# A change to a kernel

A Trainium2 kernel in Tile for eight cores. Each change is traced through the code before it is run; then its result is given, and at the end why.

## The reference

~~~python
import numpy as np
import jax
import jax.numpy as jnp
def _softmax(x, axis=-1):
    return jax.nn.softmax(x, axis=axis)
def _gelu(x):
    return jax.nn.gelu(x, approximate=True)
def _silu(x):
    return jax.nn.silu(x)
def _sigmoid(x):
    return jax.nn.sigmoid(x)
def _layernorm(x, axis=-1, eps=1e-05):
    m = jnp.mean(x, axis=axis, keepdims=True)
    v = jnp.var(x, axis=axis, keepdims=True)
    return (x - m) / jnp.sqrt(v + eps)
def _scatter_add(tgt, idx, src, axis=0):
    return tgt.at[idx].add(src)
def _segment_sum(src, seg, n):
    return jax.ops.segment_sum(src, seg, n)
kernel_name = 'mk_flamingo_gated_d1_seqx_r2_70709e'
def setup_float32(seed: int=0):
    np.random.seed(seed)
    _w = jnp.asarray
    def _rec_inputs():
        import jax
        import jax.numpy as jnp
        _rk = jax.random.key(0)
        x = -0.000125 + 0.9999 * jax.random.normal(jax.random.fold_in(_rk, 1), (2, 1024, 2048), jnp.float32)
        _lenS = 1024 - jax.random.randint(jax.random.fold_in(_rk, 7), (2,), 0, max(1, 1024 // 4) + 1, jnp.int32)
        _lenS2 = 2048 - jax.random.randint(jax.random.fold_in(_rk, 8), (2,), 0, max(1, 2048 // 4) + 1, jnp.int32)
        _ctx_4096P = jax.random.normal(jax.random.fold_in(_rk, 11), (2, 16, 2048), jnp.float32)
        _ctx_4096c = jax.random.dirichlet(jax.random.fold_in(_rk, 511), 0.3 * jnp.ones((16,), jnp.float32), (2, 2048))
        _ctx_4096t = jnp.einsum('bsk,bkd->bsd', _ctx_4096c, _ctx_4096P)
        _ctx_4096t = _ctx_4096t * jax.lax.rsqrt(jnp.mean(jnp.square(_ctx_4096t)) + 1e-12) * 0.953939
        ctx_4096 = -5.72187e-05 + 0.999849 * (_ctx_4096t + 0.3 * jax.random.normal(jax.random.fold_in(_rk, 611), (2, 2048, 2048), jnp.float32))
        _g = jax.random.normal(jax.random.fold_in(_rk, 9001), (2, 1), jnp.float32)
        _g = jnp.sign(_g) * jnp.maximum(jnp.abs(_g), 1.0) + (_g == 0) * 1.0
        g_xattn = _g[0]
        g_ffn = _g[1]
        return (x, ctx_4096, g_xattn, g_ffn)
    x, ctx_4096, g_xattn, g_ffn = _rec_inputs()
    def _L0_xattn_setup():
        import jax, jax.numpy as jnp
        import numpy as np
        QMIN = 0.0
        QMAX = 255.0
        def fake_quant(x, scale, zp):
            s = scale.reshape(())
            z = zp.reshape(())
            q = jnp.clip(jnp.round(x / s + z), QMIN, QMAX)
            return (q - z) * s
        key = jax.random.key(0)
        k1, k2 = jax.random.split(key)
        B, M, K, N = (4, 1024, 2048, 2048)
        x1 = jax.random.normal(k1, (B, M, K), dtype=jnp.float32)
        x2 = jax.random.normal(k2, (B, K, N), dtype=jnp.float32)
        x1_scale = jnp.full((1,), 8.0 / 255.0, dtype=jnp.float32)
        x1_zp = jnp.full((1,), 128.0, dtype=jnp.float32)
        x2_scale = jnp.full((1,), 8.0 / 255.0, dtype=jnp.float32)
        x2_zp = jnp.full((1,), 128.0, dtype=jnp.float32)
        return {'x1': x1, 'x2': x2, 'x1_scale': x1_scale, 'x1_zp': x1_zp, 'x2_scale': x2_scale, 'x2_zp': x2_zp}
    _L0_xattn_all = _L0_xattn_setup()
    _L0_xattn_in = {k: v for k, v in _L0_xattn_all.items() if k in ('x1_scale', 'x1_zp', 'x2_scale', 'x2_zp')}
    del _L0_xattn_all
    def _L0_ffn_setup():
        import jax, jax.numpy as jnp
        import numpy as np
        LORA_R = 16
        SCALE = 16.0 / np.sqrt(16.0)
        NUM_EXPERTS = 4
        TOP_K = 2
        IN_F = 2048
        OUT_F = 2048
        key = jax.random.key(0)
        k_x, k_a, k_b, k_r = jax.random.split(key, 4)
        x = jax.random.normal(k_x, (2, 1024, IN_F), dtype=jnp.float32)
        A = jax.random.normal(k_a, (NUM_EXPERTS, LORA_R, IN_F), dtype=jnp.float32) * (1.0 / np.sqrt(IN_F))
        B = jax.random.normal(k_b, (NUM_EXPERTS, OUT_F, LORA_R), dtype=jnp.float32) * 0.02
        Wr = jax.random.normal(k_r, (NUM_EXPERTS, IN_F), dtype=jnp.float32) * 0.02
        return {'x': x, 'A': A, 'B': B, 'Wr': Wr}
    _L0_ffn_all = _L0_ffn_setup()
    _L0_ffn_in = {k: v for k, v in _L0_ffn_all.items() if k in ('A', 'B', 'Wr')}
    del _L0_ffn_all
    return {'x': x, 'ctx_4096': ctx_4096, 'g_xattn': g_xattn, 'g_ffn': g_ffn, 'L0_xattn_x1_scale': _L0_xattn_in['x1_scale'], 'L0_xattn_x1_zp': _L0_xattn_in['x1_zp'], 'L0_xattn_x2_scale': _L0_xattn_in['x2_scale'], 'L0_xattn_x2_zp': _L0_xattn_in['x2_zp'], 'L0_ffn_A': _L0_ffn_in['A'], 'L0_ffn_B': _L0_ffn_in['B'], 'L0_ffn_Wr': _L0_ffn_in['Wr']}
def reference_float32(x, ctx_4096, g_xattn, g_ffn, L0_xattn_x1_scale, L0_xattn_x1_zp, L0_xattn_x2_scale, L0_xattn_x2_zp, L0_ffn_A, L0_ffn_B, L0_ffn_Wr):
    import jax
    import jax.numpy as jnp
    def _L0_xattn_ref(x1, x2, x1_scale, x1_zp, x2_scale, x2_zp):
        import jax, jax.numpy as jnp
        import numpy as np
        QMIN = 0.0
        QMAX = 255.0
        def fake_quant(x, scale, zp):
            s = scale.reshape(())
            z = zp.reshape(())
            q = jnp.clip(jnp.round(x / s + z), QMIN, QMAX)
            return (q - z) * s
        q1 = fake_quant(x1, x1_scale, x1_zp)
        q2 = fake_quant(x2, x2_scale, x2_zp)
        return jnp.matmul(q1, q2)
    def _L0_ffn_ref(x, A, B, Wr):
        import jax, jax.numpy as jnp
        import numpy as np
        LORA_R = 16
        SCALE = 16.0 / np.sqrt(16.0)
        NUM_EXPERTS = 4
        TOP_K = 2
        IN_F = 2048
        OUT_F = 2048
        orig_shape = x.shape
        flat = x.reshape(-1, orig_shape[-1])
        logits = flat @ Wr.T
        topk_vals, topk_idx = jax.lax.top_k(logits, TOP_K)
        T = flat.shape[0]
        neg_inf = jnp.finfo(logits.dtype).min
        sparse = jnp.full_like(logits, neg_inf)
        rows = jnp.arange(T)[:, None]
        sparse = sparse.at[rows, topk_idx].set(topk_vals)
        gates = jax.nn.softmax(sparse, axis=-1)
        mid = jnp.einsum('tf,erf->ter', flat, A)
        all_deltas = jnp.einsum('ter,eor->teo', mid, B) * SCALE
        delta = jnp.sum(gates[:, :, None] * all_deltas, axis=1)
        return delta.reshape(*orig_shape[:-1], -1)
    x = x + jnp.tanh(g_xattn[0]) * _L0_xattn_ref(_layernorm(x, axis=-1), ctx_4096, L0_xattn_x1_scale, L0_xattn_x1_zp, L0_xattn_x2_scale, L0_xattn_x2_zp)
    x = x + jnp.tanh(g_ffn[0]) * _L0_ffn_ref(_layernorm(x, axis=-1), L0_ffn_A, L0_ffn_B, L0_ffn_Wr)
    return x
_drawn_inputs = setup_float32
def setup_float32(seed=0):
    import zlib
    import numpy as np
    out = dict(_drawn_inputs(seed))
    spreads = {}
    factors = {'L0_ffn_A': 7.429, 'L0_ffn_B': 7.56, 'L0_ffn_Wr': 8.0}
    for name, (base, spread) in spreads.items():
        noise = np.random.default_rng([zlib.crc32(name.encode()), seed]).standard_normal(out[name].shape)
        drawn = base * np.exp(spread * noise) if base else spread * noise
        out[name] = jnp.asarray(drawn.astype(out[name].dtype))
    for name, factor in factors.items():
        out[name] = (out[name] * factor).astype(out[name].dtype)
    return out
def setup_inputs():
    return {k: jnp.asarray(v).astype(jnp.bfloat16) for k, v in setup_float32(0).items()}
def reference(**inputs):
    out = reference_float32(**{k: v.astype(jnp.float32) for k, v in inputs.items()})
    return jax.tree.map(lambda v: v.astype(jnp.bfloat16), out)
~~~

## The kernel

This version passes the check below.

~~~python
import contextlib
import concourse.bass as bass
import concourse.tile as tile
from concourse import mybir
from concourse.libnrt import ArmIdentity, get_dma_mask_from_physical
from concourse.masks import make_identity
BF = mybir.dt.bfloat16
F32 = mybir.dt.float32
U16 = mybir.dt.uint16
ALU = mybir.AluOpType
ACTF = mybir.ActivationFunctionType
ENG = mybir.EngineType
AX = mybir.AxisListType
NARM = 128
PA = {a.logical: a.pa for a in (ArmIdentity(k, n=NARM) for k in range(NARM))}
D = 2048
NT = 8
NS = 512
SSQ, MID, NEGM, POSM, LOG, PW = 0, 1, 65, 66, 67, 71
def mask_to(src, dst):
    return get_dma_mask_from_physical(PA[src].phys, PA[dst].phys)
def input_shard_spec():
    return {
        "x": ("core_a", None, None),
        "ctx_4096": ("core_a", None, ("core_b", "hbm")),
        "L0_ffn_B": (None, ("core_b", "hbm"), None),
    }
def kernel(tc, ins, outs):
    nc = tc.nc
    x, ctx = ins["x"], ins["ctx_4096"]
    A, Bm, Wr = ins["L0_ffn_A"], ins["L0_ffn_B"], ins["L0_ffn_Wr"]
    out = outs[0]
    groups = [list(range(8))]
    with contextlib.ExitStack() as st:
        cp = st.enter_context(tc.sbuf_pool(name="const", bufs=1))
        w2 = st.enter_context(tc.sbuf_pool(name="w2", bufs=2))
        w3 = st.enter_context(tc.sbuf_pool(name="w3", bufs=3))
        ps_a = st.enter_context(tc.psum_pool(name="psa", bufs=2))
        ps_d = st.enter_context(tc.psum_pool(name="psd", bufs=1))
        ps_q = st.enter_context(tc.psum_pool(name="psq", bufs=1))
        ps_t = st.enter_context(tc.psum_pool(name="pst", bufs=2))
        ps_s = st.enter_context(tc.psum_pool(name="pss", bufs=2))
        def T(name, shape, dt=F32):
            return cp.tile(shape, dt, name=name)
        st.enter_context(tc.manual_schedule(engines={ENG.PE, ENG.DVE, ENG.Activation, ENG.Pool, ENG.SP}))
        q1 = [T(f"q1_{t}", [128, 4, 4, 4, 32], BF) for t in range(NT)]
        rcv = [T(f"rcv{t}", [128, 4, PW]) for t in range(NT)]
        gath = [T(f"gath{t}", [128, 8, NS], BF) for t in range(NT)]
        cx = st.enter_context(tc.collective(replica_groups=groups, sems=3 * NT + 1,
                                            shared_outs=[b[:] for b in q1 + rcv + gath]))
        sc = T("sc", [1, 8], BF)
        xt = [T(f"xt{t}", [128, NS], BF) for t in range(2)] + [T(f"xtr{u}", [128, 2, NS], BF) for u in range(3)]
        cc = [T(f"cc{q}", [128, 4, NS], BF) for q in range(4)]
        xr = [T(f"xr{u}", [128, 2, NS], BF) for u in range(4)]
        wn = T("wn", [68, D], BF)
        ws = T("ws", [68, NS], BF)
        bn = T("bn", [128, 4, 4, 16], BF)
        own = x[0].rearrange("(t j r) (q c) -> j (r q) t c", j=4, r=32, q=4)
        cols = x[0].rearrange("(t p) c -> p t c", p=128)
        Af = A.rearrange("e r i -> (e r) i")
        ctxv = ctx[0].rearrange("(q i p) n -> q p i n", q=4, p=128)
        def xsrc(t):
            return xt[t][:] if t < 2 else xt[1 + t // 2][:, t % 2, :]
        def load_scalar(eng, i, k):
            eng.dma_start(sc[0:1, i:i + 1], ins[k][:].unsqueeze(0))
        def load_own(dst, lo, hi):
            for arm in tc.SwitchCoreId([ENG.SP], n=NARM):
                j = arm.logical % 4
                src = own[j, :, lo:hi, :] if hi - lo > 1 else own[j, :, lo, :]
                nc.sync.dma_start(dst[:], src)
        def load_res(u):
            for arm in tc.SwitchCoreId([ENG.SP], n=NARM):
                j = arm.logical % 4
                nc.sync.dma_start(xr[u][:], cols[:, 2 * u:2 * u + 2, j * NS:(j + 1) * NS])
        def load_ctx(q, h, after=None):
            d = nc.sync.dma_start(cc[q][:, 2 * h:2 * h + 2, :], ctxv[q][:, 2 * h:2 * h + 2, :])
            if after is not None:
                tc.add_manual_dep(d.ins, after.ins.name,
                                  mybir.DependencyInfo(mybir.DependencyClass.Sync, mybir.DependencyReason.DATA),
                                  reason="pacing")
        load_scalar(nc.scalar, 0, "L0_xattn_x1_scale")
        load_scalar(nc.scalar, 2, "L0_xattn_x1_zp")
        nc.scalar.preload_act_table_set("natural_log_exp_and_others")
        for arm in tc.SwitchCoreId([ENG.SP], n=NARM):
            for t in range(2):
                nc.sync.dma_start(xt[t][:], own[arm.logical % 4, :, t, :])
        load_ctx(0, 0)
        load_scalar(nc.sync, 1, "L0_xattn_x2_scale")
        load_scalar(nc.sync, 3, "L0_xattn_x2_zp")
        load_ctx(0, 1)
        load_ctx(1, 0)
        load_ctx(1, 1)
        load_own(xt[2], 2, 4)
        ident = T("ident", [128, 128], BF)
        make_identity(nc, ident[:])
        mk = T("mk", [128, 128])
        nc.gpsimd.memset(mk[:], 0.25)
        nc.gpsimd.affine_select(out=mk[:], in_=mk[:], compare_op=ALU.is_ge, fill=0.0, base=0,
                                pattern=[[-4, 32], [0, 4]], channel_multiplier=1)
        nc.gpsimd.affine_select(out=mk[:], in_=mk[:], compare_op=ALU.is_ge, fill=0.0, base=3,
                                pattern=[[4, 32], [0, 4]], channel_multiplier=-1)
        load_scalar(nc.gpsimd, 4, "g_xattn")
        load_scalar(nc.gpsimd, 5, "g_ffn")
        ones = T("ones", [1, 128], BF)
        nc.vector.memset(ones[:], 1.0)
        zz = T("zz", [128, NS], BF)
        nc.vector.memset(zz[:], 0.0)
        eps = T("eps", [128, 1])
        nc.vector.memset(eps[:], 1e-5)
        tots = [T(f"tot{t}", [128, PW + 4]) for t in range(NT)]
        for t in range(NT):
            nc.vector.memset(tots[t][:, PW:PW + 4], -3.0e38)
        wt = T("wt", [128, 4, 70], BF)
        nc.vector.memset(wt[:, :, 64:65], -1.0 / D)
        nc.vector.memset(wt[:, :, 65:66], 1.0 / D)
        scb = T("scb", [128, 8])
        inv = T("inv", [128, 2])
        z1, z2 = scb[:, 2:3], scb[:, 3:4]
        kx = T("kx", [128, 1])
        kf = T("kf", [128, 1])
        q2 = cc
        bt = T("bt", [64, NS], BF)
        sent, srcs = {}, []
        def group_send(sem, dst, pairs):
            for arm in tc.SwitchCoreId([ENG.Pool], n=NARM):
                me = arm.logical
                grp = me - me % 4
                peers = range(grp, grp + 4)
                mask = min((mask_to(me, p) for p in peers), key=lambda m: bin(m).count("1"))
                pieces = [([bass.Src(src)], [bass.Dst(to, rid=PA[p].rid, pnc=PA[p].pnc, write_sem=sem.sem) for p in peers])
                          for src, to in pairs(me % 4)]
                cx.remote_dma_fused([bass.RemoteDMATransfer(dma_engine_mask=mask, pieces=pieces)], local_sem=cx.sems[3 * NT])
                sent[me] = sent.get(me, 0) + bin(mask).count("1")
            cx.wait_inc(sem, 64, acquire=[dst[:]])
        def root_send(t, ot):
            sem = cx.sems[2 * NT + t]
            for arm in tc.SwitchCoreId([ENG.Pool, ENG.SP], n=NARM):
                me = arm.logical
                root = me - me % 8
                cx.remote_dma(gath[t][:, me % 8, :], ot[:], remote_sem=sem,
                              pid=PA[root].pnc, routing_id=PA[root].rid, dma_engine_mask=mask_to(me, root), local_sem=cx.sems[3 * NT])
                sent[me] = sent.get(me, 0) + bin(mask_to(me, root)).count("1")
                if t == NT - 1:
                    cx.wait_inc(cx.sems[3 * NT], sent[me], acquire_for_writing=[b[:] for b in srcs], block_collective=True)
                if me == root:
                    total = sum(bin(mask_to(root + r, root)).count("1") for r in range(8))
                    cx.wait_inc(sem, total, acquire=[gath[t][:]])
                    for b in range(2):
                        nc.sync.dma_start(out[b, t * 128:(t + 1) * 128, :],
                                          gath[t][:, b * 4:(b + 1) * 4, :].rearrange("p r c -> p (r c)"))
        dum = ps_d.tile([128, NS], F32, name="dl")
        def warm(n):
            for _ in range(n):
                nc.tensor.matmul(dum[:], zz[:, 0:128], zz[:], start=True, stop=True)
        prep = {}
        def prep_stats(ts):
            n = len(ts)
            u = ts[0]
            mv = T(f"mv{u}", [128, n, 2])
            for i, t in enumerate(ts):
                s6 = T(f"bs{t}", [128, 6])
                nc.vector.bn_stats(s6[:], xsrc(t))
                nc.vector.bn_aggr(mv[:, i, :], s6[:])
            sq = T(f"psq{u}", [128, n])
            nc.vector.tensor_tensor(sq[:], mv[:, :, 0], mv[:, :, 0], ALU.mult)
            nc.vector.tensor_tensor(mv[:, :, 1], mv[:, :, 1], sq[:], ALU.add)
            pst = ps_s.tile([128, 128], F32, name="small")
            nc.tensor.matmul(pst[:, 0:2 * n], mk[:], mv[:].rearrange("p a b -> p (a b)"), start=True, stop=True)
            prep[u] = pst
        def prep_var(ts):
            n = len(ts)
            u = ts[0]
            pm = prep[u][:, 0:2 * n].rearrange("p (a b) -> p a b", b=2)
            nm = T(f"pm{u}", [128, n])
            nc.vector.tensor_scalar(nm[:], pm[:, :, 0], -1.0, None, ALU.mult)
            m2 = T(f"pm2{u}", [128, n])
            nc.vector.tensor_tensor(m2[:], nm[:], nm[:], ALU.mult)
            v = T(f"pv{u}", [128, n])
            nc.vector.tensor_tensor(v[:], pm[:, :, 1], m2[:], ALU.subtract)
            nc.vector.tensor_scalar(v[:], v[:], 0.0, None, ALU.max)
            lv = T(f"plv{u}", [128, n])
            nc.scalar.activation(lv[:], v[:], ACTF.Ln, bias=eps[:])
            rs = T(f"prs{u}", [128, n])
            nc.scalar.activation(rs[:], lv[:], ACTF.Exp, scale=-0.5)
            prep[u] = (nm, rs)
        def prep_affine(ts):
            n = len(ts)
            u = ts[0]
            nm, rs = prep[u]
            qa = T(f"qa{u}", [128, n])
            nc.vector.tensor_scalar(qa[:], rs[:], inv[:, 0:1], None, ALU.mult)
            qb = T(f"qb{u}", [128, n])
            for i, t in enumerate(ts):
                nc.vector.tensor_scalar(qb[:, i:i + 1], qa[:, i:i + 1], nm[:, i:i + 1], z1, ALU.mult, ALU.add)
                prep["ab", t] = qa[:, i:i + 1], qb[:, i:i + 1]
        def prep_send(t):
            qa, qb = prep["ab", t]
            xu = w2.tile([128, NS], U16, name="xu")
            nc.vector.tensor_scalar(xu[:], xsrc(t), qa, qb, ALU.mult, ALU.add)
            xq = w2.tile([128, NS], BF, name="xq")
            nc.vector.tensor_scalar(xq[:], xu[:], 255.0, z1, ALU.min, ALU.subtract)
            tp = ps_q.tile([128, 4, 128], BF, name="tq")
            for i in range(4):
                nc.tensor.transpose(tp[:, i, :], xq[:, i * 128:(i + 1) * 128], ident[:])
            qu = T(f"qu{t}", [128, 4, 4, 32], BF)
            srcs.append(qu)
            done = nc.scalar.copy(qu[:].rearrange("p i q r -> p i r q"), tp[:].rearrange("p i (r q) -> p i r q", q=4))
            group_send(cx.sems[t], q1[t], lambda j: [(qu[:, i, q, :], q1[t][:, i, q, j, :])
                                                     for i in range(4) for q in range(4)])
            return done
        cus = {}
        def ctx_p1(q, h, eng):
            if h == 0:
                cus[q] = w2.tile([128, 4, NS], U16, name="cu")
            sl = slice(2 * h, 2 * h + 2)
            if eng == "act":
                nc.scalar.activation(cus[q][:, sl, :], cc[q][:, sl, :], ACTF.Identity, bias=z2, scale=inv[:, 1:2])
            else:
                nc.vector.tensor_scalar(cus[q][:, sl, :], cc[q][:, sl, :], inv[:, 1:2], z2, ALU.mult, ALU.add)
        def ctx_p2(q, h):
            sl = slice(2 * h, 2 * h + 2)
            nc.vector.tensor_scalar(q2[q][:, sl, :], cus[q][:, sl, :], 255.0, z2, ALU.min, ALU.subtract)
        acc, x2b, x2t, pays, gs = {}, {}, {}, {}, {}
        def main(t, q):
            if q == 0:
                acc[t] = ps_a.tile([128, NS], F32, name="at")
            for i in range(4):
                nc.tensor.matmul(acc[t][:], q1[t][:, i, q].rearrange("p j r -> p (j r)"), q2[q][:, i, :],
                                 start=(q == 0 and i == 0), stop=(q == 3 and i == 3))
        def s1(t):
            x2b[t] = w3.tile([128, NS], BF, name="x2b")
            nc.vector.scalar_tensor_tensor(x2b[t][:], acc[t][:], kx[:], xr[t // 2][:, t % 2, :], ALU.mult, ALU.add)
        def s2(t):
            pays[t] = T(f"pay{t}", [128, PW])
            srcs.append(pays[t])
            tp = ps_t.tile([128, 4, 128], BF, name="tp")
            for i in range(4):
                nc.tensor.transpose(tp[:, i, :], x2b[t][:, i * 128:(i + 1) * 128], ident[:])
            x2t[t] = w2.tile([128, 4, 128], BF, name="x2t")
            nc.scalar.copy(x2t[t][:], tp[:])
            sqj = w2.tile([128, NS], BF, name="sqj")
            nc.scalar.activation(sqj[:], x2b[t][:], ACTF.Square, scale=float(D) ** -0.5, accum_out=pays[t][:, SSQ:SSQ + 1])
        def s3(t):
            mp = ps_s.tile([128, 128], F32, name="small")
            for i in range(4):
                nc.tensor.matmul(mp[:, 0:70], x2t[t][:, i, :], wt[:, i, :], start=(i == 0), stop=(i == 3))
            nc.vector.tensor_copy(pays[t][:, 1:PW], mp[:, 0:70])
            group_send(cx.sems[NT + t], rcv[t], lambda j: [(pays[t][:], rcv[t][:, j, :])])
        def g1(t):
            y = tots[t]
            nc.vector.reduce_sum(y[:, 0:PW], rcv[t][:].rearrange("p s c -> p c s"), axis=AX.X)
            nv = T(f"nv{t}", [128, 1])
            nc.vector.tensor_scalar(nv[:], y[:, NEGM:NEGM + 1], y[:, POSM:POSM + 1], None, ALU.mult)
            nc.vector.tensor_scalar(nv[:], nv[:], y[:, SSQ:SSQ + 1], 0.0, ALU.add, ALU.max)
            lv = T(f"lv{t}", [128, 1])
            nc.scalar.activation(lv[:], nv[:], ACTF.Ln, bias=eps[:])
            rs = T(f"rs{t}", [128, 1])
            nc.scalar.activation(rs[:], lv[:], ACTF.Exp, scale=-0.5)
            m8 = T(f"m8{t}", [128, 8])
            nc.vector.max(m8[:], y[:, LOG:LOG + 8])
            dd = T(f"dd{t}", [128, 4])
            nc.vector.tensor_scalar(dd[:], y[:, LOG:LOG + 4], m8[:, 0:1], None, ALU.subtract)
            ex = T(f"ex{t}", [128, 4])
            nc.scalar.activation(ex[:], dd[:], ACTF.Exp, scale=rs[:])
            gs[t] = (m8, rs, ex)
        def g2(t):
            y = tots[t]
            m8, rs, ex = gs[t]
            ge = T(f"ge{t}", [128, 4])
            sg = T(f"sg{t}", [128, 1])
            nc.vector.scalar_tensor_tensor(ge[:], y[:, LOG:LOG + 4], m8[:, 1:2], ex[:], ALU.is_ge, ALU.mult, accum_out=sg[:])
            gm = T(f"gm{t}", [128, 4, 16], BF)
            nc.vector.tensor_tensor(gm[:], y[:, MID:MID + 64].rearrange("p (e r) -> p e r", e=4),
                                    ge[:].unsqueeze(2).to_broadcast([128, 4, 16]), ALU.mult)
            f = T(f"f{t}", [128, 1])
            nc.vector.reciprocal(f[:], sg[:])
            nc.vector.tensor_scalar(f[:], f[:], rs[:], kf[:], ALU.mult, ALU.mult)
            gs[t] = (gm, f)
        def s5(t):
            gm, f = gs[t]
            tp = ps_t.tile([128, 4, 128], BF, name="tp")
            nc.tensor.transpose(tp[0:64, 0, :], gm[:].rearrange("p e r -> p (e r)"), ident[:])
            gt = T(f"gt{t}", [64, 128], BF)
            nc.scalar.copy(gt[:], tp[0:64, 0, :])
            gs[t] = (gt, f)
        def s6(t):
            gt, f = gs[t]
            dl = ps_d.tile([128, NS], F32, name="dl")
            nc.tensor.matmul(dl[:], gt[:], bt[:], start=True, stop=True)
            ot = T(f"ot{t}", [128, NS], BF)
            srcs.append(ot)
            nc.vector.scalar_tensor_tensor(ot[:], dl[:], f[:], x2b[t][:], ALU.mult, ALU.add)
            root_send(t, ot)
        warm(8)
        scp = ps_s.tile([128, 128], F32, name="small")
        nc.tensor.matmul(scp[:, 0:4], ones[:], sc[:, 0:4], start=True, stop=True)
        def gates_scale():
            scg = ps_s.tile([128, 128], F32, name="small")
            nc.tensor.matmul(scg[:, 0:2], ones[:], sc[:, 4:6], start=True, stop=True)
            g = T("g", [128, 2])
            nc.vector.tensor_copy(g[:], scg[:, 0:2])
            ga = T("ga", [128, 2])
            nc.vector.scalar_tensor_tensor(ga[:], g[:], -1.0, g[:], ALU.mult, ALU.max)
            te = T("te", [128, 2])
            nc.scalar.activation(te[:], ga[:], ACTF.Exp, scale=-2.0)
            sgn = T("sgn", [128, 2])
            nc.vector.tensor_scalar(sgn[:], g[:], 0.0, 2.0, ALU.is_ge, ALU.mult)
            tn = T("tn", [128, 2])
            nc.vector.tensor_scalar(tn[:], te[:], -1.0, 1.0, ALU.mult, ALU.add)
            nc.vector.scalar_tensor_tensor(tn[:], sgn[:], -1.0, tn[:], ALU.add, ALU.mult)
            nc.vector.tensor_scalar(te[:], te[:], 1.0, None, ALU.add)
            nc.vector.reciprocal(te[:], te[:])
            nc.vector.tensor_tensor(tn[:], tn[:], te[:], ALU.mult)
            nc.vector.tensor_scalar(kx[:], tn[:, 0:1], scb[:, 0:1], scb[:, 1:2], ALU.mult, ALU.mult)
            nc.vector.tensor_scalar(kf[:], tn[:, 1:2], 4.0, None, ALU.mult)
        def weights():
            csum = T("csum", [68, 1])
            nc.scalar.activation(wn[:], wn[:], ACTF.Copy, scale=1.0 / D, accum_out=csum[:])
            wc = T("wc", [68, NS], BF)
            nc.vector.tensor_scalar(wc[:], ws[:], csum[:], None, ALU.subtract)
            tp = ps_t.tile([128, 4, 128], BF, name="tp")
            for i in range(4):
                nc.tensor.transpose(tp[:, i, 0:68], wc[:, i * 128:(i + 1) * 128], ident[0:68, 0:68])
            nc.vector.tensor_copy(wt[:, :, 0:64], tp[:, :, 0:64])
            nc.vector.tensor_copy(wt[:, :, 66:70], tp[:, :, 64:68])
        def expert_out():
            bnr = T("bnr", [128, 4, 4, 16], BF)
            nc.vector.tensor_copy(bnr[:].rearrange("p o e r -> p e o r"), bn[:])
            tp = ps_t.tile([128, 4, 128], BF, name="tp")
            for o in range(4):
                nc.tensor.transpose(tp[0:64, o, :], bnr[:, o, :, :].rearrange("p e r -> p (e r)"), ident[:])
            nc.scalar.copy(bt[:].rearrange("k (p o) -> k o p", o=4), tp[0:64, :, :])
        prep_stats([0, 1])
        nc.vector.tensor_copy(scb[:, 0:4], scp[:, 0:4])
        nc.vector.reciprocal(inv[:], scb[:, 0:2])
        warm(12)
        ctx_p1(0, 0, "dve")
        prep_var([0, 1])
        ctx_p2(0, 0)
        prep_affine([0, 1])
        d0 = prep_send(0)
        warm(2)
        d1 = prep_send(1)
        warm(5)
        ctx_p1(0, 1, "dve")
        ctx_p2(0, 1)
        for h in range(2):
            ctx_p1(1, h, "dve")
            ctx_p2(1, h)
        load_ctx(2, 0, d0)
        load_ctx(2, 1)
        load_ctx(3, 0, d1)
        load_ctx(3, 1)
        load_res(0)
        nc.sync.dma_start(wn[0:64, :], Af)
        nc.sync.dma_start(wn[64:68, :], Wr[:, :])
        for arm in tc.SwitchCoreId([ENG.SP], n=NARM):
            j = arm.logical % 4
            nc.sync.dma_start(ws[0:64, :], Af[:, j * NS:(j + 1) * NS])
            nc.sync.dma_start(ws[64:68, :], Wr[:, j * NS:(j + 1) * NS])
        load_own(xt[3], 4, 6)
        load_res(1)
        for e in range(4):
            nc.sync.dma_start(bn[:, e, :, :], Bm[e].rearrange("(p o) r -> p o r", p=128))
        load_own(xt[4], 6, 8)
        load_res(2)
        load_res(3)
        main(0, 0)
        main(1, 0)
        main(0, 1)
        main(1, 1)
        prep_stats([2, 3])
        ctx_p1(2, 0, "act")
        ctx_p1(2, 1, "dve")
        prep_var([2, 3])
        ctx_p2(2, 1)
        ctx_p2(2, 0)
        prep_affine([2, 3])
        prep_send(2)
        ctx_p1(3, 0, "act")
        ctx_p1(3, 1, "dve")
        ctx_p2(3, 1)
        ctx_p2(3, 0)
        main(0, 2)
        main(1, 2)
        prep_send(3)
        gates_scale()
        main(0, 3)
        main(1, 3)
        def body(t, fin):
            for k in range(4):
                if t < NT:
                    main(t, k)
                for fn, a in fin[k]:
                    fn(a) if a is not None else fn()
        body(2, [[(s1, 0), (s2, 0), (weights, None)],
                 [(s3, 0), (s1, 1), (s2, 1)],
                 [(s3, 1), (prep_stats, [4, 5, 6, 7]), (prep_var, [4, 5, 6, 7]), (prep_affine, [4, 5, 6, 7])],
                 [(g1, 0), (prep_send, 4), (g2, 0), (expert_out, None)]])
        body(3, [[(s5, 0), (g1, 1), (s1, 2), (s2, 2)],
                 [(s6, 0), (g2, 1), (s3, 2)],
                 [(s5, 1), (prep_send, 5)],
                 [(s6, 1)]])
        for t in range(4, NT + 2):
            a, b = [t - 1] if t <= NT else [], [t - 2]
            body(t, [[(f, i) for f, l in ((g1, b), (s1, a), (s2, a)) for i in l],
                     [(f, i) for f, l in ((g2, b), (s3, a)) for i in l],
                     [(s5, b[0])] + ([(prep_send, t + 2)] if t + 2 < NT else []),
                     [(s6, b[0])]])
~~~

## The check

Each version is built for the chip and then run in the instruction-level simulator with its race detector on. The run must end, and the outputs must be finite and agree with the reference within bounds. A version can fail by a data race, a semaphore race, a deadlock, NaN or inf, wrong values, a read of memory that it has not written, or a refusal by the build. The simulator fills memory that was never written with NaN and refuses most reads of bytes that still belong to an earlier tile. Tile gives a tile its slot at its first write; tiles of one tag take their slots in the order in which the code first writes them, while other ready work may be reordered; a deadlock over slots is found when the kernel is built.

## Change 1, to the kernel above

~~~diff
--- before.py
+++ after.py
@@ -205,8 +205,7 @@
             qu = T(f"qu{t}", [128, 4, 4, 32], BF)
             srcs.append(qu)
             done = nc.scalar.copy(qu[:].rearrange("p i q r -> p i r q"), tp[:].rearrange("p i (r q) -> p i r q", q=4))
-            group_send(cx.sems[t], q1[t], lambda j: [(qu[:, i, q, :], q1[t][:, i, q, j, :])
-                                                     for i in range(4) for q in range(4)])
+            group_send(cx.sems[t], q1[t], lambda j: [(qu[:].rearrange("p i q r -> p (i q r)"), q1[t][:].rearrange("p i q j r -> p (i q j r)")[:, j * 512:(j + 1) * 512])])
             return done
         cus = {}
         def ctx_p1(q, h, eng):
~~~

### Trace

1. The diff has one hunk, in `prep_send`. The 16 pieces `(qu[:, i, q, :], q1[t][:, i, q, j, :])` become one piece: the whole of `qu` flattened as `(i q r)`, into columns `j*512:(j+1)*512` of `q1[t]` flattened as `(i q j r)`. It touches the buffers `qu{t}` and `q1_{t}`, semaphore `cx.sems[t]` and its `wait_inc`. No pool, tag or PSUM bank changes.

2. Shapes and bounds. `qu` is `[128, 4, 4, 32]` BF, so the flat source is `[128, 512]`, 1024 bytes per partition. `q1[t]` is `[128, 4, 4, 4, 32]` BF, 2048 elements per partition. For j=0 the slice is 0:512, for j=1 it is 512:1024, and for j=3 it is 1536:2048. Both tensors are contiguous in their free dims, so both rearranges merge to a step of 1. Dim 0 stays the partition, which the Trainium skill asks of SBUF access patterns. Dtypes are equal, so nothing is cast. Legality closes.

3. Is anything left unwritten, or written twice? Four senders, me % 4 = 0..3, each write 512 disjoint columns to every peer in the group: 4 × 512 = 2048, the whole tile. No byte stays NaN and no two senders overlap. Closed by the slice bounds.

4. Does the semaphore count change with the number of pieces? `group_send` waits with `cx.wait_inc(sem, 64, acquire=[dst[:]])`. Before, `prep_send` gave 16 pieces and met 64. `s3` gives one piece, `lambda j: [(pays[t][:], rcv[t][:, j, :])]`, and waits through the same line for the same 64. So the count follows four senders of 16 each, not pieces. The local count, `sent[me] = ... + bin(mask).count("1")`, is also independent of pieces. Neither a hang nor an early pass is seen.

5. Is the send ordered after its source write, and the reads after arrival? `qu` is written by `nc.scalar.copy(qu[:].rearrange(...), ...)` and read whole by the send, as the 16 pieces did together. `srcs.append(qu)` still covers its lifetime. `main` reads `q1[t]`, which the wait acquires whole. `q1[t]` is filled once per t, so there is no reuse hazard. No race found.

6. Does the received layout match the readers? `own` maps a core's partitions to `(r q)`. The transposes give `tp[p, i, (r q)]`, and the copy stores `qu[p, i, q, r]` = the value for row 32·j + r of tile t and contraction index K = q·512 + i·128 + p, with j the sender. The old destination `q1[p, i, q, j, r]` kept i and q and put j third.

7. In the new destination, flat index `j*512 + i*128 + q*32 + r` decodes against `q1`'s strides: dim 1 has stride 512, dim 2 has 128, dim 3 has 32. So dim 1 holds the sender j, dim 2 holds the source's i, and dim 3 holds the source's q. Thus `q1[p, a, b, c, r]` = sender a's value for row 32·a + r, K = c·512 + b·128 + p.

8. The reader is unchanged: `q1[t][:, i, q].rearrange("p j r -> p (j r)")` against `q2[q][:, i, :]`. First trip, i=0, q=0: the stationary operand should hold rows 32·j + r at K = p. It holds sender 0's rows r only, with column block c at K = c·512 + p. Only block 0 is right.
   Middle trip, i=1, q=2: ctx rows are K = 1152 + p. The operand is sender 1's, b=2, so block c has K = c·512 + 256 + p. For c=2 that is 1280 + p; no block matches.
   Last trip, i=3, q=3: sender 3, K = c·512 + 384 + p, ctx K = 1920 + p; only block 3 matches, 1536 + 384.
   In general a block is right only where a = b = c in the stored triple and the trip: i = q = j.

9. Could another line undo the permutation? `ctxv` is still `(q i p)`, `q2 = cc` keeps `[q][:, i, :]`, and `s1` adds `xr` in plain row order through `acc[t]`. `q1` has no other reader. Nothing compensates.

10. Size of the error: each output sums 16 products of which one block per output row group is properly paired. The sum over K=2048 of two operands near unit scale has size near 45 before `kx`, against a residual near 1, and |g| ≥ 1 gives tanh of at least 0.76. The error is the size of the result, then feeds the second layernorm and gates. It stays finite, as all bytes are written with quantized values.

11. Weighing: shapes, coverage, semaphore counts and ordering close. The layout mismatch between the flat send and `main`'s read is certain on every schedule and for every tile. The forecast is a run that ends with finite but wrong outputs.

Verdict before the run: it gives wrong values (chance of passing: 2 in 100).

### Result

The version gave wrong values.

~~~text
AssertionError: relative error 1.446775e+00 > 2e-2
assert 1.4467745787461563 < 0.02
~~~

## Trying a fix

Steps 7 and 8 found it: the relative error 1.4467745787461563, above 0.02, comes from `main` reading a sender-major `q1[t]` as `(i q j r)`. The repair keeps the single flat piece and regroups each received tile locally before the matmuls.

~~~diff
--- before.py
+++ after.py
@@ -44,5 +44,5 @@
             return cp.tile(shape, dt, name=name)
         st.enter_context(tc.manual_schedule(engines={ENG.PE, ENG.DVE, ENG.Activation, ENG.Pool, ENG.SP}))
-        q1 = [T(f"q1_{t}", [128, 4, 4, 4, 32], BF) for t in range(NT)]
+        q1 = [T(f"q1_{t}", [128, 4, 16, 32], BF) for t in range(NT)]
         rcv = [T(f"rcv{t}", [128, 4, PW]) for t in range(NT)]
         gath = [T(f"gath{t}", [128, 8, NS], BF) for t in range(NT)]
@@ -206,5 +206,5 @@
             srcs.append(qu)
             done = nc.scalar.copy(qu[:].rearrange("p i q r -> p i r q"), tp[:].rearrange("p i (r q) -> p i r q", q=4))
-            group_send(cx.sems[t], q1[t], lambda j: [(qu[:].rearrange("p i q r -> p (i q r)"), q1[t][:].rearrange("p i q j r -> p (i q j r)")[:, j * 512:(j + 1) * 512])])
+            group_send(cx.sems[t], q1[t], lambda j: [(qu[:].rearrange("p i q r -> p (i q r)"), q1[t][:].rearrange("p j k r -> p (j k r)")[:, j * 512:(j + 1) * 512])])
             return done
         cus = {}
@@ -221,9 +221,12 @@
             nc.vector.tensor_scalar(q2[q][:, sl, :], cus[q][:, sl, :], 255.0, z2, ALU.min, ALU.subtract)
         acc, x2b, x2t, pays, gs = {}, {}, {}, {}, {}
+        ql = {}
         def main(t, q):
             if q == 0:
+                ql[t] = w2.tile([128, 16, 4, 32], BF, name="ql")
+                nc.vector.tensor_copy(ql[t][:].rearrange("p k j r -> p j k r"), q1[t][:])
                 acc[t] = ps_a.tile([128, NS], F32, name="at")
             for i in range(4):
-                nc.tensor.matmul(acc[t][:], q1[t][:, i, q].rearrange("p j r -> p (j r)"), q2[q][:, i, :],
+                nc.tensor.matmul(acc[t][:], ql[t][:, 4 * i + q].rearrange("p j r -> p (j r)"), q2[q][:, i, :],
                                  start=(q == 0 and i == 0), stop=(q == 3 and i == 3))
         def s1(t):
~~~

With k = 4*i + q, `ql[t][:, k]` holds all four senders' rows for exactly the ctx block it meets. The copy reads `q1[t]` under the same `acquire`, and the counts stay at 64. Two `ql` slots add 8 KiB per partition, on a rough total of 190 KiB against about 208. The third `ql` waits only for the earlier `main(0, ...)` matmuls, so no slot cycle appears. The space estimate and the wider copy pattern are the remaining risks. Chance of passing: 88 in 100.

The patched version passed the check.

The run confirms agreement with the reference with the single flat piece kept; the patched version was not run on a chip. The patch cures the fault: it regroups the data that `main` reads. It gives up direct reads of `q1[t]`: each tile now needs a DVE copy, which can hold later DVE work until the four senders' data arrive, and two `ql` slots. The space total in the forecast stays an estimate.

## Why change 1 failed

The deciding rule comes from the code: pushed data must end where the reader's indices look, through the destination, through a local regrouping after arrival, or through reader indices changed to match the new layout. Before the change, aiming every piece at `q1[t][:, i, q, j, :]` put the sender third, as `main` expects. A chip would meet the misplacement too, because it is address arithmetic in the code and depends on no timing.

The trace in hindsight. Steps 6 to 8 decided it, and their three trips recount correctly. One detail is false, in step 10, and the verdict does not rest on it. Step 4 rested on an inference: the printed lines show 64 for one piece in `s3` and for 16 pieces, but not how the fused send increments the semaphore. The failing run reached the comparison of values and the patched version passed with the same single piece, which settles that doubt, and that of step 5, for the simulator only. Step 10 puts the size of 45, the square root of 2048, before `kx`. `acc` sums integers in quantized units, about 45 times (255/8)^2 or 46,000, and `kx` holds both scales as well as the tanh, so 45 is the size after the scales and before the tanh. Corrected so, the estimate still agrees with an error near the size of the result.

To carry over. When a many-piece remote send is merged into one contiguous piece, decode the flat destination offset with the receiving tile's strides and compare it, for an off-diagonal trip, with the indices that the unchanged reader uses; complete coverage and an unchanged byte count do not show that the layout holds.
